# Extra TensorE matmuls in the row-maximum steps at the start of the first attention layer

A Trainium2 kernel in raw Bass, reviewed for correctness before it was run.

## The reference

~~~python
import numpy as np
import jax
import jax.numpy as jnp
def _softmax(x, axis=-1):
    return jax.nn.softmax(x, axis=axis)
def _gelu(x):
    return jax.nn.gelu(x, approximate=True)
def _silu(x):
    return jax.nn.silu(x)
def _sigmoid(x):
    return jax.nn.sigmoid(x)
def _layernorm(x, axis=-1, eps=1e-05):
    m = jnp.mean(x, axis=axis, keepdims=True)
    v = jnp.var(x, axis=axis, keepdims=True)
    return (x - m) / jnp.sqrt(v + eps)
def _scatter_add(tgt, idx, src, axis=0):
    return tgt.at[idx].add(src)
def _segment_sum(src, seg, n):
    return jax.ops.segment_sum(src, seg, n)
kernel_name = 'mk_macaron_d2_jaxref_r8_5182d2'
def setup_inputs(seed: int=0):
    np.random.seed(seed)
    _w = jnp.asarray
    def _L0_attn_setup():
        import jax, jax.numpy as jnp
        import numpy as np
        import math
        NUM_HEADS = 16
        ROPE_BASE = 10000.0
        def _rope_cos_sin(seq_len, head_dim, dtype):
            half = head_dim // 2
            inv_freq = 1.0 / ROPE_BASE ** (jnp.arange(0, head_dim, 2, dtype=jnp.float32) / head_dim)
            t = jnp.arange(seq_len, dtype=jnp.float32)
            freqs = jnp.einsum('i,j->ij', t, inv_freq)
            cos = jnp.cos(freqs).astype(dtype)[None, None]
            sin = jnp.sin(freqs).astype(dtype)[None, None]
            return (cos, sin)
        def _apply_rope(x, cos, sin):
            half = x.shape[-1] // 2
            x1, x2 = (x[..., :half], x[..., half:])
            return jnp.concatenate([x1 * cos - x2 * sin, x2 * cos + x1 * sin], axis=-1)
        key = jax.random.key(seed)
        ks = jax.random.split(key, 5)
        B, S, H = (2, 256, 256)
        scale = 1.0 / math.sqrt(H)
        return {'hidden_states': jax.random.normal(ks[0], (B, S, H), dtype=jnp.float32), 'Wq': jax.random.normal(ks[1], (H, H), dtype=jnp.float32) * scale, 'Wk': jax.random.normal(ks[2], (H, H), dtype=jnp.float32) * scale, 'Wv': jax.random.normal(ks[3], (H, H), dtype=jnp.float32) * scale, 'Wo': jax.random.normal(ks[4], (H, H), dtype=jnp.float32) * scale}
    _L0_attn_in = _L0_attn_setup()
    def _L0_ffn_setup():
        import jax, jax.numpy as jnp
        import numpy as np
        L, N, E, H, K = (256, 8, 256, 1024, 8)
        key = jax.random.key(seed)
        ks = jax.random.split(key, 6)
        return {'x': jax.random.normal(ks[0], (L, N, E), dtype=jnp.float32), 'proj1': jax.random.normal(ks[1], (H, E), dtype=jnp.float32) * 0.02, 'proj1_bias': jax.random.normal(ks[2], (H,), dtype=jnp.float32) * 0.02, 'proj2': jax.random.normal(ks[3], (E, H), dtype=jnp.float32) * 0.02, 'proj2_bias': jax.random.normal(ks[4], (E,), dtype=jnp.float32) * 0.02, 'gate_w': jax.random.normal(ks[5], (E, K), dtype=jnp.float32)}
    _L0_ffn_in = _L0_ffn_setup()
    def _L1_attn_setup():
        import jax, jax.numpy as jnp
        import numpy as np
        B, S, HID = (2, 256, 256)
        NH, NKV, HD = (16, 4, 128)
        KV_DIM = NKV * HD
        key = jax.random.key(seed)
        ks = jax.random.split(key, 7)
        sc = 0.02
        return {'hidden_states': jax.random.normal(ks[0], (B, S, HID), dtype=jnp.float32), 'Wq': jax.random.normal(ks[1], (NH * HD, HID), dtype=jnp.float32) * sc, 'Wk': jax.random.normal(ks[2], (KV_DIM, HID), dtype=jnp.float32) * sc, 'Wv': jax.random.normal(ks[3], (KV_DIM, HID), dtype=jnp.float32) * sc, 'Wo': jax.random.normal(ks[4], (HID, NH * HD), dtype=jnp.float32) * sc, 'bo': jnp.zeros((HID,), dtype=jnp.float32)}
    _L1_attn_in = _L1_attn_setup()
    def _L1_ffn_setup():
        import jax, jax.numpy as jnp
        import numpy as np
        N_BLOCKS = 6
        DIM = 256
        HIDDEN = 4 * DIM
        LN_EPS = 1e-05
        W_SCALE = 0.02
        def _block(x, w1, b1, w2, b2):
            h = jax.nn.gelu(jnp.einsum('bsd,hd->bsh', x, w1) + b1, approximate=False)
            return jnp.einsum('bsh,dh->bsd', h, w2) + b2 + x
        def _layernorm(x, g, b):
            mu = jnp.mean(x, axis=-1, keepdims=True)
            var = jnp.mean(jnp.square(x - mu), axis=-1, keepdims=True)
            return (x - mu) * jax.lax.rsqrt(var + LN_EPS) * g + b
        key = jax.random.key(seed)
        ks = jax.random.split(key, 4)
        x = jax.random.normal(ks[0], (4, 256, DIM), dtype=jnp.float32)
        W1 = jax.random.normal(ks[1], (N_BLOCKS, HIDDEN, DIM), dtype=jnp.float32) * W_SCALE
        B1 = jnp.zeros((N_BLOCKS, HIDDEN), dtype=jnp.float32)
        W2 = jax.random.normal(ks[2], (N_BLOCKS, DIM, HIDDEN), dtype=jnp.float32) * W_SCALE
        B2 = jnp.zeros((N_BLOCKS, DIM), dtype=jnp.float32)
        LN_G = jnp.ones((N_BLOCKS - 1, DIM), dtype=jnp.float32)
        LN_B = jnp.zeros((N_BLOCKS - 1, DIM), dtype=jnp.float32)
        return {'x': x, 'W1': W1, 'B1': B1, 'W2': W2, 'B2': B2, 'LN_G': LN_G, 'LN_B': LN_B}
    _L1_ffn_in = _L1_ffn_setup()
    _d = {'L0_attn_hidden_states': _L0_attn_in['hidden_states'], 'L0_attn_Wq': _L0_attn_in['Wq'], 'L0_attn_Wk': _L0_attn_in['Wk'], 'L0_attn_Wv': _L0_attn_in['Wv'], 'L0_attn_Wo': _L0_attn_in['Wo'], 'L0_ffn_proj1': _L0_ffn_in['proj1'], 'L0_ffn_proj1_bias': _L0_ffn_in['proj1_bias'], 'L0_ffn_proj2': _L0_ffn_in['proj2'], 'L0_ffn_proj2_bias': _L0_ffn_in['proj2_bias'], 'L0_ffn_gate_w': _L0_ffn_in['gate_w'], 'L1_attn_Wq': _L1_attn_in['Wq'], 'L1_attn_Wk': _L1_attn_in['Wk'], 'L1_attn_Wv': _L1_attn_in['Wv'], 'L1_attn_Wo': _L1_attn_in['Wo'], 'L1_attn_bo': _L1_attn_in['bo'], 'L1_ffn_W1': _L1_ffn_in['W1'], 'L1_ffn_B1': _L1_ffn_in['B1'], 'L1_ffn_W2': _L1_ffn_in['W2'], 'L1_ffn_B2': _L1_ffn_in['B2'], 'L1_ffn_LN_G': _L1_ffn_in['LN_G'], 'L1_ffn_LN_B': _L1_ffn_in['LN_B']}
    _x0 = _d['L0_attn_hidden_states']
    _d['L0_attn_hidden_states'] = jax.random.normal(jax.random.fold_in(jax.random.key(seed), 1), (2, 1024, 256), dtype=_x0.dtype)
    del _x0
    return _d
def reference(L0_attn_hidden_states, L0_attn_Wq, L0_attn_Wk, L0_attn_Wv, L0_attn_Wo, L0_ffn_proj1, L0_ffn_proj1_bias, L0_ffn_proj2, L0_ffn_proj2_bias, L0_ffn_gate_w, L1_attn_Wq, L1_attn_Wk, L1_attn_Wv, L1_attn_Wo, L1_attn_bo, L1_ffn_W1, L1_ffn_B1, L1_ffn_W2, L1_ffn_B2, L1_ffn_LN_G, L1_ffn_LN_B):
    def _L0_attn_ref(hidden_states, Wq, Wk, Wv, Wo):
        import jax, jax.numpy as jnp
        import numpy as np
        import math
        NUM_HEADS = 16
        ROPE_BASE = 10000.0
        def _rope_cos_sin(seq_len, head_dim, dtype):
            half = head_dim // 2
            inv_freq = 1.0 / ROPE_BASE ** (jnp.arange(0, head_dim, 2, dtype=jnp.float32) / head_dim)
            t = jnp.arange(seq_len, dtype=jnp.float32)
            freqs = jnp.einsum('i,j->ij', t, inv_freq)
            cos = jnp.cos(freqs).astype(dtype)[None, None]
            sin = jnp.sin(freqs).astype(dtype)[None, None]
            return (cos, sin)
        def _apply_rope(x, cos, sin):
            half = x.shape[-1] // 2
            x1, x2 = (x[..., :half], x[..., half:])
            return jnp.concatenate([x1 * cos - x2 * sin, x2 * cos + x1 * sin], axis=-1)
        B, S, H = hidden_states.shape
        nh = NUM_HEADS
        hd = H // nh
        def proj(W):
            y = jnp.einsum('bsh,oh->bso', hidden_states, W)
            return y.reshape(B, S, nh, hd).transpose(0, 2, 1, 3)
        q, k, v = (proj(Wq), proj(Wk), proj(Wv))
        cos, sin = _rope_cos_sin(S, hd, hidden_states.dtype)
        q = _apply_rope(q, cos, sin)
        k = _apply_rope(k, cos, sin)
        scores = jnp.einsum('bhqd,bhkd->bhqk', q, k) / math.sqrt(hd)
        causal = jnp.triu(jnp.full((S, S), -jnp.inf, dtype=scores.dtype), k=1)
        scores = scores + causal[None, None]
        probs = jax.nn.softmax(scores, axis=-1)
        ctx = jnp.einsum('bhqk,bhkd->bhqd', probs, v)
        ctx = ctx.transpose(0, 2, 1, 3).reshape(B, S, H)
        out = jnp.einsum('bsh,oh->bso', ctx, Wo)
        return out
    def _L0_ffn_ref(x, proj1, proj1_bias, proj2, proj2_bias, gate_w):
        import jax, jax.numpy as jnp
        import numpy as np
        L, N, E, H, K = (256, 8, 256, 1024, 8)
        dst = jnp.argmax(jnp.einsum('lne,ek->lnk', x, gate_w), axis=-1)
        h = jax.nn.gelu(jnp.einsum('lne,he->lnh', x, proj1) + proj1_bias, approximate=False)
        out = jnp.einsum('lnh,eh->lne', h, proj2) + proj2_bias
        del dst
        return out
    def _L1_attn_ref(hidden_states, Wq, Wk, Wv, Wo, bo):
        import jax, jax.numpy as jnp
        import numpy as np
        B, S, HID = (2, 256, 256)
        NH, NKV, HD = (16, 4, 128)
        KV_DIM = NKV * HD
        b, s, _ = hidden_states.shape
        q = (hidden_states @ Wq.T).reshape(b, s, NH, HD).transpose(0, 2, 1, 3)
        k = (hidden_states @ Wk.T).reshape(b, s, NKV, HD).transpose(0, 2, 1, 3)
        v = (hidden_states @ Wv.T).reshape(b, s, NKV, HD).transpose(0, 2, 1, 3)
        g = NH // NKV
        k_rep = jnp.repeat(k, g, axis=1)
        v_rep = jnp.repeat(v, g, axis=1)
        qf = q.astype(jnp.float32)
        kf = k_rep.astype(jnp.float32)
        scores = jnp.einsum('bhqd,bhkd->bhqk', qf, kf)
        causal = jnp.tril(jnp.ones((s, s), dtype=bool))[None, None]
        neg = jnp.finfo(scores.dtype).min
        scores = jnp.where(causal, scores, neg)
        attn = jax.nn.softmax(scores, axis=-1).astype(v.dtype)
        out = jnp.einsum('bhqk,bhkd->bhqd', attn, v_rep)
        out = out.transpose(0, 2, 1, 3).reshape(b, s, NH * HD)
        return out @ Wo.T + bo
    def _L1_ffn_ref(x, W1, B1, W2, B2, LN_G, LN_B):
        import jax, jax.numpy as jnp
        import numpy as np
        N_BLOCKS = 6
        DIM = 256
        HIDDEN = 4 * DIM
        LN_EPS = 1e-05
        W_SCALE = 0.02
        def _block(x, w1, b1, w2, b2):
            h = jax.nn.gelu(jnp.einsum('bsd,hd->bsh', x, w1) + b1, approximate=False)
            return jnp.einsum('bsh,dh->bsd', h, w2) + b2 + x
        def _layernorm(x, g, b):
            mu = jnp.mean(x, axis=-1, keepdims=True)
            var = jnp.mean(jnp.square(x - mu), axis=-1, keepdims=True)
            return (x - mu) * jax.lax.rsqrt(var + LN_EPS) * g + b
        for i in range(N_BLOCKS):
            x = _block(x, W1[i], B1[i], W2[i], B2[i])
            if i < N_BLOCKS - 1:
                x = _layernorm(x, LN_G[i], LN_B[i])
        return x
    x = L0_attn_hidden_states
    x = x + 0.5 * _L0_ffn_ref(_layernorm(x, axis=-1), L0_ffn_proj1, L0_ffn_proj1_bias, L0_ffn_proj2, L0_ffn_proj2_bias, L0_ffn_gate_w)
    x = x + _L0_attn_ref(_layernorm(x, axis=-1), L0_attn_Wq, L0_attn_Wk, L0_attn_Wv, L0_attn_Wo)
    x = x + 0.5 * _L0_ffn_ref(_layernorm(x, axis=-1), L0_ffn_proj1, L0_ffn_proj1_bias, L0_ffn_proj2, L0_ffn_proj2_bias, L0_ffn_gate_w)
    x = x + 0.5 * _L1_ffn_ref(_layernorm(x, axis=-1), L1_ffn_W1, L1_ffn_B1, L1_ffn_W2, L1_ffn_B2, L1_ffn_LN_G, L1_ffn_LN_B)
    x = x + _L1_attn_ref(_layernorm(x, axis=-1), L1_attn_Wq, L1_attn_Wk, L1_attn_Wv, L1_attn_Wo, L1_attn_bo)
    x = x + 0.5 * _L1_ffn_ref(_layernorm(x, axis=-1), L1_ffn_W1, L1_ffn_B1, L1_ffn_W2, L1_ffn_B2, L1_ffn_LN_G, L1_ffn_LN_B)
    return x
_drawn_inputs = setup_inputs
def setup_inputs(seed=0):
    import zlib
    import numpy as np
    out = dict(_drawn_inputs(seed))
    spreads = {'L1_attn_bo': (0.0, 0.1),
     'L1_ffn_B1': (0.0, 0.1),
     'L1_ffn_B2': (0.0, 0.1),
     'L1_ffn_LN_G': (1.0, 0.2),
     'L1_ffn_LN_B': (0.0, 0.1)}
    factors = {'L0_ffn_proj1_bias': 7.437}
    for name, (base, spread) in spreads.items():
        noise = np.random.default_rng([zlib.crc32(name.encode()), seed]).standard_normal(out[name].shape)
        drawn = base * np.exp(spread * noise) if base else spread * noise
        out[name] = jnp.asarray(drawn.astype(out[name].dtype))
    for name, factor in factors.items():
        out[name] = (out[name] * factor).astype(out[name].dtype)
    return out
~~~

## The kernel before

This version passed the check below.

Parts that the change does not touch are left out, as marked.

~~~python
from contextlib import ExitStack
import concourse.bass as bass
import numpy as np
from concourse import mybir
from concourse.alu_op_type import AluOpType as ALU
PART = 128
BATCH, SEQ, DIM = 2, 1024, 256
TOKENS = BATCH * SEQ
HIDDEN = 1024
BLOCKS = 6
CHUNK = 512
CHUNKS = TOKENS // CHUNK
TILES = TOKENS // PART
TPC = CHUNK // PART
KD = DIM // PART
HT = HIDDEN // PART
EPS = 1e-5
HEADS = 16
HD0 = DIM // HEADS
HD1 = 128
KV1 = 4
GROUP = 4
GROUPS = BATCH * HEADS // GROUP
QT = SEQ // PART
ROPE_BASE = 10000.0
MASKED = -1e30
RSQRT_GUESS = 0x5F3759DF
# ... lines 28 to 31 left out
FFN_BLOCKS = (1, 1, BLOCKS, BLOCKS)
PHASES = len(FFN_BLOCKS)
PT_SLOTS = 4
STEPS = 2 * 2 * PART + PART // 2
HROW = PART // 2
VW = HD0 + 1
V_W = 4 * KD * DIM
P_STEPS = 3
STACK = 3 * HD0
LAG = 3
def P_AT(qt):
    return PART * qt * (qt + 1) // 2
PARTS = ((1, 0), (0, 1), (0, 0))
PRE = (0, 1, 3)
def build(nc, a):
    f32, f32r, i32, bf16 = mybir.dt.float32, mybir.dt.float32r, mybir.dt.int32, mybir.dt.bfloat16
    ACT = mybir.ActivationFunctionType
    AX = mybir.AxisListType
    ctx = ExitStack()
    with ctx:
        def sb(name, shape, dt=f32, stack=ctx):
            return stack.enter_context(nc.sbuf_tensor(name, shape, dt))
        def sem(name):
            return ctx.enter_context(nc.semaphore(name))
# ... lines 56 to 106 left out
        w_in = ExitStack()
        w_qkv = sb("w_qkv", [PART, 2, V_W + KD * DIM], f32r, w_in)
        w_in.close()
        q_own = sb("q_own", [PART, 2, SEQ], f32r, att)
# ... lines 111 to 130 left out
        V_F = (v_first, v_second)
        PT0 = [pT0_first[:, n, :, :] for n in range(P_STEPS - 1)] + [pT0_last[:, :, :]]
        xT_QK = [tuple(xT[:, part, :, b * SEQ:(b + 1) * SEQ] for part in range(2)) for b in range(BATCH)]
        QK = [(q_xb[:, :, :], k_xb[:, :, :]), xT_QK[0], (q_own[:, :, :], k_own[:, :, :]), xT_QK[1]]
        qk_dram = nc.dram_tensor("qk_dram", (2, DIM, 2, TOKENS), f32, kind="Internal").ap()
        ps = ctx.enter_context(nc.psum_tensor("ps", [PART, 8, CHUNK], f32))
        HPS, YPS, TPS = 0, 4, 6
# ... lines 138 to 211 left out
        EARLY = 2
        BEGUN = (1, 3)
# ... lines 214 to 269 left out
        def pe_transpose_chunk(pe, s, banks=TPS):
            pe.wait_ge(xn_ready, s + 1)
            wait(pe, aff_done, s)
            for k in range(KD):
                for t in range(TPC):
                    last = nc.tensor.transpose(ps[:, banks + k, t * PART:(t + 1) * PART],
                                               xn[:, t, k * PART:(k + 1) * PART], ident[:])
            last.then_inc(tr_ready, 1)
        def pe_transpose_first(pe):
            for t in range(TPC):
# ... lines 280 to 283 left out
                for k in range(KD):
                    last = nc.tensor.transpose(ps[:, TPS + k, t * PART:(t + 1) * PART],
                                               xn[:, t, k * PART:(k + 1) * PART], ident[:])
            last.then_inc(tr_ready, 1)
        def pe_step(pe, p, at, prev):
# ... lines 289 to 299 left out
            def mm1(j):
                wait(pe, gelu_done, HT * g + j + 1 - 4)
                first = True
                parts = ((1, 0), (0, 0), (0, 1)) if begin and j == 0 else PARTS
                for wp, xp in parts:
                    if begin and j == 0 and xp == 1:
                        pe.wait_ge(xT_ready, 1)
                    for k in range(KD):
                        last = nc.tensor.matmul(
                            ps[:, HPS + j % 4, :],
                            w[par][:, wp, 0, k * HIDDEN + j * PART:k * HIDDEN + (j + 1) * PART],
# ... lines 311 to 332 left out
        def pe_second(pe, at, j):
            g, s, c, blk, par, kind = at
            pe.wait_ge(low_done, HT * g + j + 1)
            for t in range(TPC):
                if j == 0 and t % 2 == 0:
                    wait(pe, y_free, 2 * g - 1 + t // 2)
                for n, (hp, wp) in enumerate(PARTS):
                    last = nc.tensor.matmul(
                        y_ps[:, t, :], hid[:, hp, j % 4, t * PART:(t + 1) * PART],
                        w[par][:, wp, 1, j * DIM:(j + 1) * DIM],
                        start=j == 0 and n == 0 and t % 2 == 0, stop=j == HT - 1 and n == 2,
                        skip_group_check=True)
                if j == HT - 1 and t == 1:
                    last.then_inc(y_half, 1)
# ... lines 347 to 389 left out
        NORM_LINKS = 14
# ... lines 391 to 531 left out
        def dve_entry(dve, p):
            if p.k != 0:
                return
            dve.wait_ge(x_loaded[0], 16)
            for part in dve_norm(dve, 0, 0, False, 0, 0, first=True):
                part()
            entry_low(dve, nc.vector, p, (0, 1))
# ... lines 539 to 613 left out
        S_PS, AV_PS, MISC_PS = 0, 6, 7
        T_BANKS = (4, 5)
        ORDER = dict(
# ... lines 617 to 625 left out
        EARLY_AT = (1, 2)
# ... lines 627 to 648 left out
        USES = count_in("pe", ("k", "v", "w", "q", "wo", "n"), A1_MISC)
        HIGHS = count_in("act", ("k", "w", "q", "n"), A1_HIGHS)
# ... lines 651 to 662 left out
        BANK_USED = {0: -1, 1: -1, 2: 0, 3: 0, 4: 2, 5: 4, 6: 5, 7: 6}
# ... lines 664 to 729 left out
        def pe_att(pe, i1):
            i, b, g = group_of(i1)
            def scores(h, qt):
# ... lines 733 to 739 left out
                for bank in range((width + CHUNK - 1) // CHUNK):
                    n = min(CHUNK, width - bank * CHUNK)
                    dst = ps[:, base + bank, 0:n]
                    q, k = slice(qt * PART, (qt + 1) * PART), slice(bank * CHUNK, bank * CHUNK + n)
                    diagonal = bank == qt // 4
                    for x3, (qp, kp) in enumerate(PARTS):
                        last = nc.tensor.matmul(dst, q_sb[:, h % 2, qp, q], k_sb[:, kp, k],
                                                start=x3 == 0, stop=x3 == 2 and not diagonal)
                    if diagonal:
                        last = nc.tensor.matmul(ps[:, base + bank, n - PART:n], ident_b[:], mask_b[:],
                                                start=False, stop=True)
                last.then_inc(s_ready, 1)
            def transpose(h, m):
# ... lines 753 to 756 left out
                for qi in range(q0, TPC):
                    last = nc.tensor.transpose(ps[:, T_BANKS[m % 2], qi * PART:(qi + 1) * PART],
                                               p_rows(4 * qc + qi)[:, kt * PART:(kt + 1) * PART], ident[:])
                last.then_inc(pt_ready, 1)
            def product(h, m):
# ... lines 762 to 768 left out
                for n, (vp, pp) in enumerate(PARTS):
                    last = nc.tensor.matmul(ps[:, AV_PS, cols], v_sb[:, vp, kt, :], pT[:, pp, m % PT_SLOTS, cols],
                                            start=kt == 0 and n == 0, stop=kt == 3 + 4 * qc and n == 2)
                last.then_inc(av_done, 1)
            def project(which, h, half):
# ... lines 774 to 779 left out
                else:
                    wait(pe, misc_free, uses(i1, which, h, half))
                first = True
                for wp, xp in PARTS:
                    for k in range(KD):
                        last = nc.tensor.matmul(ps[:, projection_bank(which, half, i1, h), :], a1_piece(wp, which, h, k),
                                                xT[:, xp, k, bass.ds(b * SEQ + half * CHUNK, CHUNK)],
                                                start=first, stop=(wp, xp) == (0, 0) and k == KD - 1)
                        first = False
                last.then_inc(misc_ready, 1)
            def transpose_early(h, n):
# ... lines 791 to 793 left out
                for t in range(TPC):
                    last = nc.tensor.transpose(ps[:, MISC_PS, t * PART:(t + 1) * PART],
                                               xn[:, t, k * PART:(k + 1) * PART], ident[:])
                last.then_inc(misc_ready, 1)
            def transpose_values(h, r):
                wait(pe, misc_free, uses(i1, "w", h, r))
                for t in range(TPC):
                    last = nc.tensor.transpose(ps[:, MISC_PS, t * PART:(t + 1) * PART],
                                               xTf[:, r, t * PART:(t + 1) * PART], ident[:])
                last.then_inc(misc_ready, 1)
            def out_tiles(t0, weight, done):
                for t in range(2):
                    for n, (cp, wp) in enumerate(PARTS):
                        last = nc.tensor.matmul(ps[:, MISC_PS, t * DIM:(t + 1) * DIM],
                                                ctxT[:, cp, (t0 + t) * PART:(t0 + t + 1) * PART], weight(wp),
                                                start=t == 0 and n == 0, stop=n == 2, skip_group_check=True)
                last.then_inc(done, 1)
            def head_output(h, r):
# ... lines 812 to 818 left out
        def act_att(act, i1):
# ... lines 820 to 839 left out
            def projected(which, h, half):
                act.wait_ge(misc_ready, uses(i1, which, h, half) + 1)
                if which == "w":
                    wait(act, av_done, 12 * GROUP * i - 4 * (1 - half))
                    dst = v_sb[:, 0, 4 * half:4 * half + 4, :].rearrange("p t n -> p (t n)")
                else:
                    wait(act, s_ready, QT * (GROUP * i + h - (which == "q")))
                    dst = (k_sb if which == "k" else q_sb[:, h % 2])[:, 0, half * CHUNK:(half + 1) * CHUNK]
                src = ps[:, projection_bank(which, half, i1, h), :]
                nc.scalar.activation(dst, src, ACT.Copy).then_inc(misc_high, 1)
            def early(h, n):
                c, k = n // KD, n % KD
# ... lines 852 to 857 left out
        def dve_att(dve, i1):
            i, b, g = group_of(i1)
            def maximum(h, qt):
                dve.wait_ge(s_ready, QT * (GROUP * i + h) + qt + 1)
                nc.vector.tensor_reduce(negmax[:, h % 2, qt:qt + 1], score_view(qt), AX.X, ALU.max,
                                        negate=True).then_inc(max_ready, 1)
            def inverse(h, qt):
                dve.wait_ge(exp_done, QT * (GROUP * i + h) + qt + 1)
# ... lines 866 to 889 left out
            def add_head(h, r):
# ... lines 891 to 894 left out
                for t in range(2):
                    dst = x[:, bass.ds(b * QT + 2 * r + t, 1), :].rearrange("p o e -> p (o e)")
                    last = nc.vector.scalar_tensor_tensor(dst, ps[:, MISC_PS, t * DIM:(t + 1) * DIM],
                                                          rowinv[:, h % 2, 2 * r + t:2 * r + t + 1], dst,
                                                          ALU.mult, ALU.add)
                last.then_inc(misc_free, 1)
# ... lines 901 to 924 left out
        PIECES = [(chunk, qk, half) for chunks, halves in (((0, 1), (0,)), ((0, 1), (1,)), ((2, 3), (0, 1)))
                  for chunk in chunks for half in halves for qk in range(2)]
        N_PIECES = len(PIECES)
        V_FROM, U_FROM = 6, 10
        def a0_split(piece):
            if piece == 3:
                return w_o, slice(0, KD * DIM), slice(V_W + KD * DIM, A0_W)
            cols = (slice(V_W, V_W + KD * DIM), slice(0, 2 * KD * DIM), slice(2 * KD * DIM, V_W))[piece]
            return w_qkv, cols, cols
        def rope_piece(n):
            chunk, qk, half = PIECES[n]
# ... lines 936 to 1033 left out
        TILE_STEPS = [(0, kt) for kt in range(4)] + [(1, kt) for kt in (0, 5, 1, 6, 2, 7, 3, 4)]
        ROW_STEPS = [[(4, 0)], None, [(5, 0)], [(6, 0)], [(3, 0)], [(2, 0)], [(1, 0), (5, 1)], None,
                     [(7, 0)], [(6, 1)], [(7, 1)], [(0, 0), (4, 1)]]
        T_GROUP = 2 * len(TILE_STEPS)
        AHEAD, AV_LAG = 8, 1
        ORDER_A0 = ("TTTTUUAUU TTTTUUAUUC TTTTUUAUU TTTTA "
                    "TTTTUUAUU TTTTUUAUUC TTTTUUAUU TTTTUUAUU "
                    "TTTTUUAUUN TTTTA TTTTUUAUU TTTTUUAUU ").replace(" ", "")
        RING_PS = (4, 5, 7)
        AV0_PS = 6
        def plan_a0():
            todo, last_t = [], T_GROUP * GROUPS
            def rows_of(j):
                g, (u, p) = j // T_GROUP, divmod(j % T_GROUP, 2)
                if ROW_STEPS[u]:
                    todo.extend(("U", g, u, p, a) for a in range(2))
                if j % T_GROUP == T_GROUP - 1:
                    todo.append(("J", g))
                if g and j % T_GROUP == 1:
                    todo.append(("N", g - 1))
            todo.append(("S",))
            norm = {n: (n,) for n in range(6)}
            beside = 0
            def rows_once():
                nonlocal beside
                if beside < T_GROUP + AHEAD:
                    rows_of(beside)
                    beside += 1
            for n in range(N_PIECES):
                for swap in range(2):
                    todo.append(("Q", n, swap))
                    if n >= U_FROM:
                        rows_once()
                    todo.append(("P", n, swap))
                    if n >= U_FROM:
                        rows_once()
                if value_pair(n) is not None:
                    todo.append(("V", value_pair(n)))
                if n >= U_FROM:
                    rows_once()
                todo += [("L", k) for k in norm.get(n, ())]
                if n == V_FROM + 1:
                    todo.append(("G",))
            for j in range(beside, T_GROUP + AHEAD):
                rows_of(j)
            late, steps = {}, last_t // 2
            begin = {0: [("Y", 0)], 1: [("Y", 1)], 2: [("Y", 2), ("H", 0)], 3: [("Y", 3), ("H", 1)],
                     4: [("Y", 4), ("H", 2)], 5: [("Y", 5), ("H", 3)], 6: [("R", 0, 0), ("R", 0, 1)],
                     8: [("Y", 6)], 10: [("R", 1, 0), ("R", 1, 1)]}
            halves = [(u, p, a) for u in range(len(ROW_STEPS)) if ROW_STEPS[u] for p in range(2) for a in range(2)]
            tile, product, turned, behind, lagging = 0, 0, 1, AV_LAG, []
            def weigh():
                nonlocal product
                g, s = divmod(product, len(TILE_STEPS))
                qc, kt = TILE_STEPS[s]
                product += 1
                todo.append(("A", g, s))
                if (qc, kt) in ((0, 3), TILE_STEPS[-1]):
                    todo.append(("X", g, qc))
                    lagging.append(("C", g, qc))
            def context():
                _, g, qc = lagging.pop(0)
                todo.append(("C", g, qc))
                i, b = (tile - 1) // 4 if tile < 2 * last_t else steps, g // GROUP
                for n in range(4 if qc and g % GROUP == GROUP - 1 else 0):
                    late.setdefault(i + 1 + n // 2, []).append(("E", b, n // 2, n % 2))
                    late.setdefault(i + 3 + n // 2, []).append(("O", b, n))
            row = sum(word[0] == "U" for word in todo)
            for letter in ORDER_A0 * GROUPS:
                if letter == "T":
                    i, (p, a) = tile // 4, divmod(tile % 4, 2)
                    if tile % 4 == 0:
                        todo += late.pop(i - 1, [])
                        todo += begin.get(i - (GROUPS - 1) * len(TILE_STEPS), [])
                    todo.append(("T", i // len(TILE_STEPS), i % len(TILE_STEPS), p, a))
                    tile += 1
                elif letter == "U" and row < len(halves) * GROUPS:
                    todo.append(("U", row // len(halves), *halves[row % len(halves)]))
                    row += 1
                    if row % len(halves) == 0:
                        todo.append(("J", row // len(halves) - 1))
                elif letter == "N" and turned < GROUPS:
                    todo.append(("N", turned))
                    turned += 1
                elif letter == "A" and behind:
                    behind -= 1
                elif letter == "A":
                    weigh()
                elif letter == "C" and lagging:
                    context()
            while product < steps:
                weigh()
            while lagging:
                context()
            for i in sorted(late):
                todo += late[i]
            return todo
        PLAN = plan_a0()
        RING = [word for word in PLAN if word[0] in "UNCEOR"]
        BY_BOTH = [item for item in RING if item[0] in "NER"]
        def run_a0(todo):
            for word in PLAN:
                if word[0] in todo:
                    todo[word[0]](*word[1:])
        def tile_step(s):
            qc, kt = TILE_STEPS[s]
            q0 = max(0, kt - 4 * qc) * PART
            return qc, kt, q0, CHUNK - q0, kt >= 4 * qc
        def row_step(u):
            qt, kc = ROW_STEPS[u][0]
            return min(CHUNK, (qt + 1) * PART - kc * CHUNK), kc == qt // 4
        def ring_bank(item):
            n = RING.index(item)
            return n, ps[:, RING_PS[n % 3], :]
        def pe_attend_a0(pe):
            def ring(item):
                n, bank = ring_bank(item)
                wait(pe, ring_free, n - 2)
                return bank
            def causal(a, dst, turned, part, first=None):
                rows64 = slice(a * HROW, (a + 1) * HROW)
                at = (2 * turned + part) * PART
                return nc.tensor.matmul(dst[:, part * HROW:(part + 1) * HROW], steps_b[rows64, at:at + PART],
                                        steps_b[rows64, 4 * PART:4 * PART + HROW], start=first is True,
                                        stop=part == 1 and first is None, skip_group_check=first is not None)
            def second_tail():
                for j in range(HT - 3, HT):
                    pe_second(pe, tail(phase(0)), j)
            def piece_terms(n, swap, terms):
                token, seq, qk, half, slot = rope_piece(n)
                at = ((2 * qk + swap) * KD) * DIM + half * PART
                for wp, xp, k in terms:
                    last = nc.tensor.matmul(ps[:, 2 * slot + swap, :],
                                            w_qkv[:, wp, at + k * DIM:at + k * DIM + PART],
                                            xT[:, xp, k, bass.ds(token, CHUNK)], start=(wp, xp, k) == (1, 0, 0),
                                            stop=(wp, xp, k) == (0, 0, KD - 1), skip_group_check=True)
                return last
            TERMS = [(wp, xp, k) for wp, xp in PARTS for k in range(KD)]
            def piece_begin(n, swap):
                pe.wait_ge(a_low, rope_piece(n)[2] + 2)
                pe.wait_ge(xT_ready, S_ATT[0] - (2 if n < 8 else 1 if n < 12 else 0))
                if n >= 2:
                    pe.wait_ge(rope_taken, n - 1)
                piece_terms(n, swap, TERMS[:3])
            def piece(n, swap):
                piece_terms(n, swap, TERMS[3:]).then_inc(proj_ready, 1)
            def values(m):
                if m == 0:
                    pe.wait_ge(aff_done, S_ATT[0] - 1)
                pe.wait_ge(xT_ready, S_ATT[0] - (1 if m < 6 else 0))
                wait(pe, v_taken, m)
                first = True
                for t in range(2):
                    for wp, xp in PARTS:
                        for k in range(KD):
                            tok = slice((2 * m + t) * PART, (2 * m + t + 1) * PART)
                            last = nc.tensor.matmul(ps[:, AV0_PS, t * DIM:(t + 1) * DIM], xT[:, xp, k, tok],
                                                    w_qkv[:, wp, V_W + k * DIM:V_W + (k + 1) * DIM], start=first,
                                                    stop=(wp, xp) == (0, 0) and k == KD - 1, skip_group_check=True)
                            first = False
                last.then_inc(v_ready, 1)
            def rows(g, u, p, a):
                width, diagonal = row_step(u)
                if (g, u, p, a) == (0, 0, 0, 0):
                    pe.wait_ge(aff_done, S_ATT[0])
                if (u, p, a) == (0, 0, 0):
                    pe.wait_ge(qk_loaded[g % 4], 192 * (g // 4 + 1))
                dst = ring(("U", g, u, p, a))
                blocks = ROW_STEPS[u]
                together = len(blocks) > 1
                stack = slice(a * HROW, a * HROW + STACK)
                def masks(n):
                    for part in range(2 if diagonal else 0):
                        last = causal(a, dst[:, (n + 1) * width - PART:(n + 1) * width], 0, part,
                                      n == 0 and part == 0 if together else None)
                    return last
                if together:
                    for n in range(len(blocks)):
                        masks(n)
                for n, (qt, kc) in enumerate(blocks):
                    last = nc.tensor.matmul(dst[:, n * width:(n + 1) * width],
                                            QK[g % 4][0][stack, p, qt * PART:(qt + 1) * PART],
                                            QK[g % 4][1][stack, p, kc * CHUNK:kc * CHUNK + width],
                                            start=not together, stop=together or not diagonal,
                                            skip_group_check=together)
                if diagonal and not together:
                    last = masks(0)
                last.then_inc(ring_ready, 1)
            def tiles(g, s, p, a):
                qc, kt, q0, width, diagonal = tile_step(s)
                i = T_GROUP * g + 2 * s + p
                if (g, s, p, a) == (0, 0, 0, 0):
                    pe.wait_ge(rope_taken, N_PIECES)
                if a == 0:
                    if s == 0:
                        pe.wait_ge(mx_loaded[g % 4][p], 64 * (g // 4 + 1))
                    wait(pe, t_exp, i - 1)
                dst, stack = ps[:, 2 * p + a, 0:width], slice(a * HROW, a * HROW + STACK + 2)
                last = nc.tensor.matmul(dst, QK[g % 4][1][stack, p, kt * PART:(kt + 1) * PART],
                                        QK[g % 4][0][stack, p, qc * CHUNK + q0:(qc + 1) * CHUNK],
                                        start=True, stop=not diagonal)
                for part in range(2 if diagonal else 0):
                    last = causal(a, dst, 1, part)
                if a == 1:
                    last.then_inc(t_ready, 1)
            def weighted(g, s):
                qc, kt, q0, width, _ = tile_step(s)
                step = len(TILE_STEPS) * g + s
                pe.wait_ge(t_exp, 2 * step + 2)
                if (g, s) == (0, 0):
                    pe.wait_ge(v_taken, TILES // 2)
                    pe.wait_ge(v_ones, 5)
                if kt == 0:
                    wait(pe, ctx_taken, 2 * g + qc)
                for h in range(GROUP):
                    mine = slice(32 * h, 32 * h + 32)
                    at = (g % GROUP * GROUP + h) * VW
                    last = nc.tensor.matmul(ps[mine, AV0_PS, q0:q0 + width],
                                            V_F[g // GROUP][:, kt, at:at + 32],
                                            PT0[step % P_STEPS][:, h, 0:width], start=kt == 0,
                                            stop=(qc, kt) in ((0, 3), TILE_STEPS[-1]), skip_group_check=True)
                last.then_inc(av0_done, 1)
            def turn_maxima(g):
                dst = ring(("N", g))
                pe.wait_ge(max_joined, g + 1)
                nc.tensor.transpose(dst[:, 0:PART], nmx[:, g % 2, :], ident[:]).then_inc(ring_ready, 1)
            def turn_context(g, qc):
                dst = ring(("C", g, qc))
                pe.wait_ge(ctx_taken, 2 * g + qc + 1)
                for t in range(TPC):
                    last = nc.tensor.transpose(dst[:, t * PART:(t + 1) * PART],
                                               ctx_raw[:, qc, t * PART:(t + 1) * PART], ident[:])
                last.then_inc(ring_ready, 1)
            def turn_back(b, k, half):
                dst = ring(("E", b, k, half))
                pe.wait_ge(ring_free, RING.index(("C", GROUP * b + GROUP - 1, 1)) + 1)
                for t in range(TPC):
                    last = nc.tensor.transpose(dst[:, t * PART:(t + 1) * PART],
                                               ctx_n[:, TPC * half + t, k * PART:(k + 1) * PART], ident[:])
                last.then_inc(ring_ready, 1)
            def output(b, r):
                dst = ring(("O", b, r))
                pe.wait_ge(ring_free, RING.index(("E", b, 1, 1)) + 1)
                pe.wait_ge(a_low, 4)
                first = True
                for t in range(2):
                    tok = slice((2 * r + t) * PART, (2 * r + t + 1) * PART)
                    for cp, wp in PARTS:
                        for k in range(KD):
                            last = nc.tensor.matmul(dst[:, t * DIM:(t + 1) * DIM], ctxT0[:, cp, k, tok],
                                                    w_o[:, wp, k * DIM:(k + 1) * DIM], start=first,
                                                    stop=(cp, wp) == (0, 0) and k == KD - 1, skip_group_check=True)
                            first = False
                last.then_inc(ring_ready, 1)
            def turn_early(c, k):
                dst = ring(("R", c, k))
                pe.wait_ge(xn_early, c + 1)
                for t in range(TPC):
                    last = nc.tensor.transpose(dst[:, t * PART:(t + 1) * PART], xn[:, t, k * PART:(k + 1) * PART],
                                               ident[:])
                last.then_inc(ring_ready, 1)
            run_a0(dict(R=turn_early, S=second_tail, Q=piece_begin, P=piece, V=values, G=lambda: pe_transpose_chunk(pe, tail(phase(0))[1], YPS),
                        U=rows, T=tiles, A=weighted, N=turn_maxima, C=turn_context, E=turn_back, O=output))
        def act_attend_a0(act):
            def tiles(g, s, p, a):
                width = tile_step(s)[3]
                step = len(TILE_STEPS) * g + s
                if a == 0:
                    return
                act.wait_ge(t_ready, 2 * step + p + 1)
                wait(act, av0_done, step - P_STEPS + 1)
                nc.scalar.activation(PT0[step % P_STEPS][:, 2 * p:2 * p + 2, 0:width],
                                     ps[:, 2 * p:2 * p + 2, 0:width], ACT.Exp).then_inc(t_exp, 1)
            def take_context(g, qc):
                act.wait_ge(av0_done, len(TILE_STEPS) * g + 8 * qc + 4)
                if (g, qc) == (0, 0):
                    for stored in rope_stored:
                        act.wait_ge(stored, 16 * N_PIECES // 2)
                if g:
                    act.wait_ge(ring_ready, RING.index(("C", g - 1, qc)) + 1)
                nc.scalar.activation(ctx_raw[:, qc, :], ps[:, AV0_PS, :], ACT.Copy).then_inc(ctx_taken, 1)
            def high_maxima(g):
                n, src = ring_bank(("N", g))
                act.wait_ge(ring_ready, n + 1)
                if g >= 2:
                    for loaded in mx_loaded[(g - 2) % 4]:
                        act.wait_ge(loaded, 64 * ((g - 2) // 4 + 1))
                nc.scalar.activation(nmT[:, g % 2, 0, :], src[0:GROUP * QT, 0:PART], ACT.Copy).then_inc(ring_high, 1)
            def high_context(b, k, half):
                n, src = ring_bank(("E", b, k, half))
                act.wait_ge(ring_ready, n + 1)
                if b:
                    act.wait_ge(ring_ready, RING.index(("O", b - 1, 3)) + 1)
                nc.scalar.activation(ctxT0[:, 0, k, half * CHUNK:(half + 1) * CHUNK], src, ACT.Copy)\
                    .then_inc(ring_high, 1)
            def values(m):
                act.wait_ge(v_ready, m + 1)
                at = 2 * m % QT
                nc.scalar.activation(
                    V_F[2 * m // QT][:, at:at + 2, 0:HEADS * VW].rearrange("p t (h d) -> p t h d", h=HEADS)[:, :, :, 0:HD0],
                    ps[:, AV0_PS, :].rearrange("p (t h d) -> p t h d", t=2, h=HEADS), ACT.Copy).then_inc(v_taken, 1)
            def piece(n, swap):
                slot = n % 2
                if not swap:
                    return
                act.wait_ge(rope_sum, n + 1)
                if n >= 2:
                    act.wait_ge(rope_stored[slot], 16 * (n // 2))
                nc.scalar.activation(rope_hl[:, 0, slot, :], rope[:, 2, slot, :], ACT.Copy)\
                    .then_inc(rope_high, 1)
            def high_early(c, k):
                n, src = ring_bank(("R", c, k))
                act.wait_ge(ring_ready, n + 1)
                nc.scalar.activation(xT[:, 0, k, c * CHUNK:(c + 1) * CHUNK], src, ACT.Copy).then_inc(ring_high, 1)
            run_a0(dict(R=high_early, H=lambda q: entry_high(act, phase(1), (q,)),
                        P=piece, V=values, G=lambda: act_affine(act, tail(phase(0))[1], CHUNKS - 1, 0, YPS),
                        T=tiles, X=take_context, N=high_maxima, E=high_context))
        def dve_attend_a0(dve):
            def rows(g, u, p, a):
                (qt, kc), blocks, (width, _) = ROW_STEPS[u][0], len(ROW_STEPS[u]), row_step(u)
                if (g, u, p, a) == (0, 0, 0, 0):
                    dve.wait_ge(v_ones, 1)
                n, src = ring_bank(("U", g, u, p, a))
                at = (GROUP * kc + 2 * p + a) * QT + qt
                dve.wait_ge(ring_ready, n + 1)
                to, of = nmx[:, g % 2, at:at + 1], src[:, 0:width]
                if blocks == 2:
                    to = nmx[:, g % 2, at:at + GROUP * QT + 5:GROUP * QT + 4]
                    of = src[:, 0:2 * width].rearrange("p (n w) -> p n w", n=2)
                nc.vector.tensor_reduce(to, of, AX.X, ALU.max, negate=True).then_inc(ring_free, 1)
            def join_maxima(g):
                dve.wait_ge(ring_free, RING.index(("U", g, len(ROW_STEPS) - 1, 1, 1)) + 1)
                low, high = (nmx[:, g % 2, c * GROUP * QT:(c + 1) * GROUP * QT]
                             .rearrange("p (h t) -> p h t", t=QT)[:, :, 4:QT] for c in range(2))
                nc.vector.tensor_tensor(low, low, high, ALU.min).then_inc(max_joined, 1)
            def low_maxima(g):
                _, src = ring_bank(("N", g))
# ... lines 1371 to 1394 left out
            def output(b, r):
                n, src = ring_bank(("O", b, r))
                dst = x[:, b * QT + 2 * r:b * QT + 2 * r + 2, :]
                dve.wait_ge(ring_ready, n + 1)
                nc.vector.tensor_tensor(dst, src.rearrange("p (t e) -> p t e", t=2), dst, ALU.add)\
                    .then_inc(ring_free, 1)
            early = dve_early_norm(dve, phase(1))
# ... lines 1402 to 1428 left out
            run_a0(dict(Y=begin_next, R=low_early, S=lambda: dve_take(dve, p, at), P=piece, L=lambda k: norm[k](),
                        G=lambda: dve_low_input(dve, at[1], at[2]), U=rows, J=join_maxima, N=low_maxima, C=normalise, E=low_context, O=output))
        steps_raw = rb[:, 1:TPC, :].rearrange("p t e -> p (t e)")[:, 0:STEPS]
        ATT_END = {0: (ring_free, len(RING)), 1: (misc_free, A1_MISC * GROUPS + 2 * EARLY)}
        S_ATT = {0: CHUNKS * 2, 1: CHUNKS * (2 + 1 + 1 + BLOCKS) - EARLY}
        ATT_BEFORE = {1: 0, 3: 1}
# ... lines 1435 to 1498 left out
        def _(pool):
# ... lines 1500 to 1511 left out
            for k in range(PHASES):
# ... lines 1513 to 1515 left out
                if k == 3:
                    pool.wait_ge(mm2_done, HT * (p.g0 - CHUNKS))
                    pool_split_a1(pool, 0, True, range(6))
                    for c in range(CHUNKS):
                        if c == CHUNKS - 1:
                            pool.wait_ge(mm2_done, HT * p.g0)
                            pool_split_a1(pool, 0, True, range(6, 10))
                        pool.wait_ge(xn_ready, S_ATT[1] - CHUNKS + 1 + c)
                        tiles = slice(c * TPC, (c + 1) * TPC)
# ... lines 1525 to 1559 left out
        def _(dve):
            dve.wait_ge(tab_ready, 1)
            for k in range(PHASES):
# ... lines 1563 to 1571 left out
                dve_tail(dve, p)
        @block.tensor
        def _(pe):
            pe.wait_ge(tab_loaded, 32)
# ... lines 1576 to 1586 left out
def rotation():
# ... lines 1588 to 1590 left out
    cos = np.tile(np.cos(angles), (2, 1))
    sin = np.concatenate([-np.sin(angles), np.sin(angles)])
    one = np.stack([np.tile(v, (PART // HD0, 1)) for v in (cos, sin)], axis=1)
    return np.concatenate([one * f(HD0 ** -0.5), one], axis=1).astype(f)
def layout(d):
# ... lines 1596 to 1606 left out
    wq, wk, wv, wo = (d[f"L0_attn_{n}"] for n in ("Wq", "Wk", "Wv", "Wo"))
    w_a0 = np.concatenate([heads(wq), heads(wq, True), heads(wk), heads(wk, True), heads(wv), heads(wo)], axis=1)
    row, col, half = np.arange(PART)[:, None] % HROW, np.arange(PART)[None], PART // 2
    steps = np.concatenate([col < row, col < row + half, col > row, col > row + half,
# ... lines 1611 to 1633 left out
def kernel(**inputs):
# ... lines 1635 to 1638 left out
    aps = {n: nc.dram_tensor(f"in_{n}", v.shape, mybir.dt.from_np(v.dtype), kind="ExternalInput").ap()
           for n, v in arrays.items()}
    aps["out"] = nc.dram_tensor("out", (TOKENS, DIM), mybir.dt.float32, kind="ExternalOutput").ap()
# ... lines 1642 to 1645 left out
~~~

## The change

The row-maximum steps of group 1 that run before the first score tiles are paced by VectorE's reductions, so TensorE has idle gaps there and its clock may fall back. The change puts one full-size matmul in front of each of these steps, using the projection weights as both operands, to keep the array busy. Its product goes into the ring bank that the step already owns, and the step's own matmul with `start=True` overwrites it. No semaphore count changes.

~~~diff
--- before.py
+++ after.py
@@ -1201,8 +1201,10 @@
                 dst = ring(("U", g, u, p, a))
                 blocks = ROW_STEPS[u]
                 together = len(blocks) > 1
                 stack = slice(a * HROW, a * HROW + STACK)
+                if g == 1 and 2 * u + p < 8:
+                    nc.tensor.matmul(dst, w_qkv[:, 0, 0:PART], w_qkv[:, 0, 0:CHUNK], start=True, stop=True)
                 def masks(n):
                     for part in range(2 if diagonal else 0):
                         last = causal(a, dst[:, (n + 1) * width - PART:(n + 1) * width], 0, part,
                                       n == 0 and part == 0 if together else None)
~~~

## The check

The check is the build for the chip, then a run in the instruction-level simulator with its race detector on. The run must end, and the outputs must be finite and agree with the reference within bounds. The ways it can end:

A. it passes
B. a data race: two accesses to the same memory (SBUF, PSUM or DRAM) that nothing orders, a PSUM bank conflict among them
C. a semaphore race: a wait that different increments can meet, or an increment or clear that is not ordered with a wait and can change what the wait sees
D. deadlock or hang: instructions wait on each other for ever, whether the build finds the cycle, the simulator stops, or the run times out
E. NaN or inf turns up in an output or on the way
F. wrong values: finite, but they differ from the reference by more than the check allows
G. a read of memory that was never written or still holds another tile's data, or an access out of bounds
H. the build refuses the kernel: no space, an operand or instruction that the hardware rules do not allow, or a check of the builder such as low-precision accumulation
I. the chip stops the program with an error

## The review, before the run

**Which trips get the new matmul.** `2 * u + p < 8` means u in 0..3, and `ROW_STEPS[1]` is None. That leaves u = 0, 2, 3, with two values of p and two of a, so 12 extra matmuls. In `plan_a0` these are j = 24..31 of `range(beside, T_GROUP + AHEAD)`, with T_GROUP = 24 and AHEAD = 8. `rows_once` runs three times for each of n = 10..15, so `beside` is 18 when the piece loop ends. All 12 therefore come after the last `("P", 15, 1)` and after the last `("V", …)`.

**PSUM destination: safe.** `dst = ring(...)` has already waited on `ring_free`, so the previous reader of the bank is done. The three steps are (4,0), (5,0) and (6,0). Each has width 512, is not diagonal and has one block. The real matmul has `start=not together`, which is True, and covers all 128 partitions and 512 columns, so it overwrites the dummy product. Both run on TensorE in order, and `ring_ready` is incremented only by the later one. VectorE cannot read early.

**Semaphores: safe.** The added matmul carries no `then_inc` and no wait. Every count of `ring_ready`, `ring_free` and `qk_loaded` stays the same, so no deadlock arises.

**Operand rules: safe.** The stationary operand is 128 by 128 and the moving one 128 by 512. Both are f32r and within the row of V_W + KD·DIM = 2560 columns. The output is exactly one bank. The bytes were written long before, since the pieces read the same columns after `a_low`.

**Numerics: safe.** The product is finite and discarded.

**SBUF source: the doubtful place.** `w_qkv` is allocated on its own stack, and `w_in.close()` follows at once. The next allocation, `q_own = sb("q_own", [PART, 2, SEQ], f32r, att)`, takes the space just given back. `w_qkv` takes 2·2560·4 = 20480 bytes per partition and `q_own` 8192. The operand `w_qkv[:, 0, 0:CHUNK]` is the first 2048 bytes, which is `q_own[:, 0, 0:512]`.

`q_own` is the Q operand of slot 2: `QK = [..., (q_own[:, :, :], k_own[:, :, :]), ...]`. DMAs from `qk_dram` fill it for group 2, and they signal `qk_loaded[2]`.

Before the change, TensorE's last reads of `w_qkv` were `piece(15, 1)`, ending in `.then_inc(proj_ready, 1)`, and the last `values`, ending in `.then_inc(v_ready, 1)`. A load into `q_own` needs only those reads finished, whether through these counts or through the rope and value semaphores that follow them. The issuing code is not shown, but nothing in group 1's rows would be a reason to hold it.

It also cannot wait for all of group 1. `ORDER_A0` holds 40 U's per group, with N after 32. Group 1 has 28 left after the early 12, so four U's of group 2 come before `("N", 1)`, and the first of them waits for `qk_loaded[2]`.

The new reads come after those release points. TensorE's only load wait here is `pe.wait_ge(qk_loaded[g % 4], ...)` with g = 1, which covers `xT_QK[0]` and says nothing of `q_own`. It first waits on `qk_loaded[2]` at g = 2. So nothing makes the load wait for these reads, and nothing makes these reads wait for the load.

The timing also overlaps. Between piece 15 and the first new matmul lie 12 row steps of group 0, each paced by a VectorE reduction, which is about when group 2's load would be in flight. Discarding the product does not remove the conflict, because the detector compares accesses. The two tensor names do not help either, as the bytes are the same.

The least trusted place is the read of `w_qkv[:, 0, 0:CHUNK]` after that buffer has been handed to `q_own`. It would be harmless only if the unseen load happened to wait for a late event in group 1.

Chances: A 8%, B 86%, C 1%, D 1%, E 0.5%, F 0.5%, G 2%, H 0.5%, I 0.5%.

Forecast: B.

## The result

The version failed with a data race.

~~~text
RaceCondition: Single-core race (core 0)
WRITE(q_own) without proper synchronization with prior op READ(w_qkv) which is PE instruction #1064, but this WRITE is only synchronized with PE instructions through #1049. The current op is SDMA packets on HWDGE queue of SP (qSPDynamicHW) engines 0,1,2,3,4,5,6,7,8,9,10,11,12,13,14,15 (#64 on engine 0).
Prior Instruction I-12601 :  PE Matmult wait:S[ring_free]>=50 out=[dt.float32@ps_set+2560:[[4096, 128], [1, 512]]] in=[dt.float32r@w_qkv_set:[[5120, 128], [1, 512]], dt.float32r@w_qkv_set:[[5120, 128], [1, 128]]] start_tensor_calc=True stop_tensor_calc=True tile_size=(128, 128) tile_position=(0, 0) 
Current Instruction I-139 :  SP DMACopy wait:S[k_ones]>=3 out=[dt.float32@q_own_set:[[2048, 16], [1024, 2], [1, 1024]]] in=[dt.float32@qk_dram_set+524288:[[4096, 16], [131072, 2], [1, 1024]]] queue=qSPDynamicHW mode=Copy oob_is_err=True cce_op=AluOpType.bypass single_packet=False ant_dge_precooked=True  update:S[qk_loaded_2]+=16
Prior Instruction Traceback:
  File
~~~

## The repair

A later version passed the same check. Against the failing version:

~~~diff
--- before.py
+++ after.py
@@ -1196,20 +1196,20 @@
                 width, diagonal = row_step(u)
                 if (g, u, p, a) == (0, 0, 0, 0):
                     pe.wait_ge(aff_done, S_ATT[0])
                 if (u, p, a) == (0, 0, 0):
                     pe.wait_ge(qk_loaded[g % 4], 192 * (g // 4 + 1))
                 dst = ring(("U", g, u, p, a))
                 blocks = ROW_STEPS[u]
                 together = len(blocks) > 1
                 stack = slice(a * HROW, a * HROW + STACK)
-                if g == 1 and 2 * u + p < 8:
-                    nc.tensor.matmul(dst, w_qkv[:, 0, 0:PART], w_qkv[:, 0, 0:CHUNK], start=True, stop=True)
+                if g == 1 and u in (2, 3):
+                    nc.tensor.matmul(dst, w_qkv[:, 1, V_W:V_W + PART], w_qkv[:, 1, V_W:V_W + CHUNK], start=True, stop=True)
                 def masks(n):
                     for part in range(2 if diagonal else 0):
                         last = causal(a, dst[:, (n + 1) * width - PART:(n + 1) * width], 0, part,
                                       n == 0 and part == 0 if together else None)
                     return last
                 if together:
                     for n in range(len(blocks)):
                         masks(n)
                 for n, (qt, kc) in enumerate(blocks):
~~~

## Why

**The shared bytes.** `w_in.close()` gives back the space of `w_qkv`, and the next line allocates `q_own`. `w_qkv` holds 2·2560 = 5120 words per partition, and `q_own` holds 2·1024 = 2048. The race report shows that the two share bytes. The added matmul reads `w_qkv[:, 0, 0:PART]` and `w_qkv[:, 0, 0:CHUNK]`, which are words 0 to 511. If `q_own` starts at the first word, as the printed allocation order suggests, those are also `q_own[:, 0, 0:512]`.

**The writer.** The flagged DMA copies 16 partitions of 2 by 1024 words from `qk_dram` into `q_own`. It updates `qk_loaded_2`, which serves groups 2 and 6. Its source offset 524288 = 128·4096 is row 128 at token 0, in batch 0, so it belongs to group 2's load. On those partitions it covers words 0 to 2047 of `q_own`, and so, with that start, everything the added matmul reads there.

**The reader.** The message prints `wait:S[ring_free]>=50`. `ring` waits for `n - 2`, so n = 52 in `RING`.
- Group 0 has 10 row steps of 4 words each, which take 0 to 39.
- Group 1's u = 0 takes 40 to 43.
- `("N", 0)` follows at 44, because `rows_of` adds it at j = 25.
- u = 2 takes 45 to 48 and u = 3 takes 49 to 52.

The flagged read is therefore the one in front of `("U", 1, 3, 1, 1)`, the last of the twelve.

**The missing order.** The added matmul has no `then_inc`. The step's own matmul increments `ring_ready`, but the load did not wait for a count that late. The tool says that the write is ordered with TensorE only through #1049, while the read is #1064.

Counting back with one instruction per matmul, steps 45 to 51 take two each, #1050 to #1063. `rows_once` runs five times for each n from 10 on, twice per `swap` and once after, so j = 24 ends n = 14 and j = 25 to 29 fall in n = 15. The last u = 0 steps and `("N", 0)`, at j = 25, come before `("P", 15, 0)`, and the u = 2 steps begin at j = 28, right after `("P", 15, 1)`. #1049 is then the last matmul of `piece(15, 1)`, the one with `.then_inc(proj_ready, 1)`, provided that `value_pair(15)`, which is not printed, is None. On this count the load is ordered behind the u = 0 reads, and the eight reads at u = 2 and 3 are the loose ones. The numbering rule is an inference; the distance of 15 fits it.

The load cannot wait for `("N", 1)` either. Four U's of group 2 precede it, and the first waits on `qk_loaded[2]`. That alone would not rule out a wait for the twelve steps themselves.

**The repair.** The change of operand removes the fault. `w_qkv[:, 1, V_W:V_W + CHUNK]` covers words 2560 + 2048 = 4608 to 5119, the last 512 of the buffer. `q_own` is allocated in the space just given back and is 2048 words long. If it starts at the first word, as the printed allocation order suggests, it ends at word 2047 and the read no longer touches it. The bytes were also written earlier: `values` reads the same columns with `wp` = 1.

The new condition `u in (2, 3)` does not remove the race. It keeps the very step that the tool flagged, and drops the four u = 0 reads. Nothing above shows why those were dropped.

With that start the new operand cures the conflict with `q_own`; it does not merely hide it from the checker. No ordering was added, however, and the repaired line still reads a tensor whose space has been given back. It depends on what lies at words 4608 to 5119 at that time. The allocations after `q_own` are among the lines left out. The passing run shows that no unordered access to those bytes was reported.

**What stays open.** The code that issues the load and the increments behind `k_ones` are left out. The report names one read and one write. Whether other reads of the twelve, or other copies of group 2's load, would also have been reported is not shown, and neither is whether the extra matmuls changed any timing.

## On a chip

Probably only the checker objects: the racing read can pick up old or new words, but its product goes to a ring bank that the step's own matmul, with `start=True`, overwrites in full before `ring_ready` is raised. The DMA's data is not altered by a read, and the Trainium skill's SBUF page says that DMA and engine ports are separate. This rests on the code and that page; nothing was run on a chip.

## The review in hindsight

The forecast was right in letter and cause. The deciding step was to read past the tensor's name: "`w_in.close()` follows at once. The next allocation, `q_own = ...`, takes the space just given back." It then asked what makes group 2's load wait for the new reads, and used `ORDER_A0` to show that the load cannot wait for `("N", 1)`, which by itself leaves room for a wait on the twelve steps.

One step was a miscount: "`rows_once` runs three times for each of n = 10..15". The printed loop calls it five times, so `beside` is 30 when the piece loop ends, and the four u = 0 steps come before `("P", 15, 1)`. "The new reads come after those release points" therefore holds for eight of the reads, not for all twelve, and the 12 row steps of group 0 that the review put between piece 15 and the first new matmul are not there.

Taking the end of the pieces as a point that frees the buffer agrees with the report: the tool's #1049, counted back from #1064, fits the last matmul of `piece(15, 1)`. On that count four of the reads were ordered and eight were loose. The code that ties the load to that matmul is not printed.

## What to carry to other kernels

A read whose result is thrown away is still a read. When a change adds one, find which bytes the operand occupies and whether its space has been handed to another tensor by then. Then find the wait that holds back the next writer of those bytes, and check that it counts the completion of the new read, or of a later engine instruction that cannot finish before it. An increment on a later instruction of the same engine helps only if that writer waits for it, directly or through other waits.
